# A change to a kernel

A Trainium2 kernel in Tile. Each change is traced through the code before it is run; then its result is given, and at the end why.

## The inputs

From the reference program:

~~~python
kernel_name = 'mk_pixart_seq_d1_seqx_r4_8f379d'
~~~

The reference program's inputs, by name, type and shape:

~~~text
x: float32 [8, 512, 256]
cond_1024: float32 [8, 256]
ctx_1024: float32 [8, 64, 256]
L0_xcond_ln_gamma: float32 [256]
L0_xcond_ln_beta: float32 [256]
L0_xcond_Wq: float32 [256, 256]
L0_xcond_Wk: float32 [256, 256]
L0_xcond_Wv: float32 [256, 256]
L0_xcond_router_W: float32 [768, 3]
L0_xcond_router_b: float32 [3]
L0_xcond_e_w1: float32 [3, 768, 512]
L0_xcond_e_b1: float32 [3, 512]
L0_xcond_e_w2: float32 [3, 512, 256]
L0_xcond_e_b2: float32 [3, 256]
L0_xcond_gate_w1: float32 [768, 256]
L0_xcond_gate_b1: float32 [256]
L0_xcond_gate_w2: float32 [256, 256]
L0_xcond_gate_b2: float32 [256]
L0_xcond_out_w: float32 [256, 256]
L0_xcond_out_b: float32 [256]
~~~

## The kernel

This version passes the check below.

~~~python
from contextlib import ExitStack
import concourse.bass as bass
import concourse.tile as tile
from concourse import mybir
from concourse.masks import make_identity
from concourse._compat import with_exitstack
F32 = mybir.dt.float32
AF = mybir.ActivationFunctionType
ALU = mybir.AluOpType
AX = mybir.AxisListType
PSUM = bass.MemoryType.PSUM
@with_exitstack
def kernel_body(
    ctx: ExitStack,
    tc: tile.TileContext,
    x: bass.AP,
    cond: bass.AP,
    context: bass.AP,
    ln_gamma: bass.AP,
    ln_beta: bass.AP,
    Wq: bass.AP,
    Wk: bass.AP,
    Wv: bass.AP,
    router_W: bass.AP,
    router_b: bass.AP,
    e_w1: bass.AP,
    e_b1: bass.AP,
    e_w2: bass.AP,
    e_b2: bass.AP,
    gate_w1: bass.AP,
    gate_b1: bass.AP,
    gate_w2: bass.AP,
    gate_b2: bass.AP,
    out_w: bass.AP,
    out_b: bass.AP,
    out: bass.AP,
):
    nc = tc.nc
    P = 128
    B, T, H = x.shape
    CT = context.shape[1]
    E, C3, RH = e_w1.shape
    KH = H // P
    NT = T // P
    RC = RH // P
    NE = E * RC
    NCH = NE + H // P
    G0 = E * RH
    R0 = G0 + H
    WC = R0 + E
    SC = CT + E
    LN_EPS = 1e-5
    SCALE = float(H) ** -0.5
    const = ctx.enter_context(tc.tile_pool(name="const", bufs=1))
    setup = ctx.enter_context(tc.tile_pool(name="setup", bufs=2))
    xpool = ctx.enter_context(tc.tile_pool(name="xpool", bufs=4))
    work = ctx.enter_context(tc.tile_pool(name="work", bufs=2))
    hpool = ctx.enter_context(tc.tile_pool(name="hpool", bufs=4))
    ps_h = ctx.enter_context(tc.tile_pool(name="ps_h", bufs=2, space=PSUM))
    ps_m = ctx.enter_context(tc.tile_pool(name="ps_m", bufs=2, space=PSUM))
    ps_o = ctx.enter_context(tc.tile_pool(name="ps_o", bufs=2, space=PSUM))
    def misc(name):
        return ps_m.tile([P, 512], F32, tag="m", name=name)
    x_sb = {}
    def load_x(b):
        x_sb[b] = xpool.tile([P, NT, H], F32, tag="x", name=f"x_{b}")
        nc.sync.dma_start(x_sb[b], x[b].rearrange("(t p) d -> p t d", p=P))
    def rows_of(w):
        return w.rearrange("(k p) n -> p k n", p=P)
    def weight(src, name, eng):
        t = const.tile([P, src.shape[0] // P, src.shape[1]], F32, tag=name, name=name)
        eng.dma_start(t, rows_of(src))
        return t
    ctx_sb = const.tile([P, B * CT // P, H], F32, tag="ctx_sb", name="ctx_sb")
    nc.sync.dma_start(ctx_sb, context.flatten_outer_dims().rearrange("(t p) d -> p t d", p=P))
    load_x(0)
    wv_sb = weight(Wv, "wv_sb", nc.scalar)
    wk_sb = weight(Wk, "wk_sb", nc.scalar)
    wq_sb = weight(Wq, "wq_sb", nc.scalar)
    NR = NE + 3 * KH + E * KH
    rows = const.tile([NR, P], F32, tag="rows", name="rows")
    r = 0
    for src, n in (
        (e_b1.rearrange("e (c p) -> (e c) p", p=P), NE),
        (gate_b1.rearrange("(c p) -> c p", p=P), KH),
        (ln_gamma.rearrange("(c p) -> c p", p=P), KH),
        (ln_beta.rearrange("(c p) -> c p", p=P), KH),
        (e_b2.rearrange("e (c p) -> (e c) p", p=P), E * KH),
    ):
        nc.sync.dma_start(rows[r : r + n, :], src)
        r += n
    cond_sb = const.tile([B, H], F32, tag="cond_sb", name="cond_sb")
    nc.sync.dma_start(cond_sb, cond)
    w1 = const.tile([P, 2 * KH, WC], F32, tag="w1", name="w1")
    for lo in (KH, 0):
        sl = slice(lo * P, (lo + KH) * P)
        for e in range(E):
            nc.gpsimd.dma_start(
                w1[:, lo : lo + KH, e * RH : (e + 1) * RH], rows_of(e_w1[e, sl, :])
            )
        nc.gpsimd.dma_start(w1[:, lo : lo + KH, G0:R0], rows_of(gate_w1[sl, :]))
        nc.gpsimd.dma_start(w1[:, lo : lo + KH, R0:WC], rows_of(router_W[sl, :]))
    anchor = slice(2 * H, 3 * H)
    rwc = const.tile([P, KH, E], F32, tag="rwc", name="rwc")
    nc.scalar.dma_start(rwc, rows_of(router_W[anchor, :]))
    def row_to_all(src, name):
        t = const.tile([P, src.shape[0]], F32, tag=name, name=name)
        nc.scalar.dma_start(t, src.partition_broadcast(P))
        return t
    rb_bc = row_to_all(router_b, "rb_bc")
    gb2_bc = row_to_all(gate_b2, "gb2_bc")
    ob_bc = row_to_all(out_b, "ob_bc")
    ow_sb = weight(out_w, "ow_sb", nc.scalar)
    gw2_sb = weight(gate_w2, "gw2_sb", nc.scalar)
    ident = const.tile([P, P], F32, tag="ident", name="ident")
    make_identity(nc, ident)
    eps_t = const.tile([P, 1], F32, tag="eps_t", name="eps_t")
    nc.vector.memset(eps_t, LN_EPS)
    cols = const.tile([P, NR], F32, tag="cols", name="cols")
    pt = misc("pt_rows")
    nc.tensor.transpose(pt[:, :NR], rows, ident[:NR, :NR])
    nc.vector.tensor_copy(cols, pt[:, :NR])
    b1_c = cols[:, :NCH]
    gamma_c = cols[:, NCH : NCH + KH]
    beta_c = cols[:, NCH + KH : NCH + 2 * KH]
    b2_c = cols[:, NCH + 2 * KH :]
    condT = const.tile([P, KH, B], F32, tag="condT", name="condT")
    pt = misc("pt_cond")
    for k in range(KH):
        nc.tensor.transpose(pt[:, k * B : (k + 1) * B], cond_sb[:, k * P : (k + 1) * P], ident[:B, :B])
    nc.vector.tensor_copy(condT.rearrange("p k b -> p (k b)"), pt[:, : KH * B])
    ctxT = const.tile([P, KH, B * CT], F32, tag="ctxT", name="ctxT")
    for k in range(KH):
        pt = misc(f"pt_ctx_{k}")
        for t in range(B * CT // P):
            nc.tensor.transpose(pt[:, t * P : (t + 1) * P], ctx_sb[:, t, k * P : (k + 1) * P], ident)
        nc.vector.tensor_copy(ctxT[:, k, :], pt)
    wqT = const.tile([P, KH, H], F32, tag="wqT", name="wqT")
    for k in range(KH):
        pt = misc(f"pt_wq_{k}")
        for i in range(KH):
            nc.tensor.transpose(pt[:, i * P : (i + 1) * P], wq_sb[:, i, k * P : (k + 1) * P], ident)
        nc.vector.tensor_copy(wqT[:, k, :], pt[:, :H])
    def project(w_sb, src, evacuate, name):
        for m in range(KH):
            ps = misc(f"ps_{name}_{m}")
            for k in range(KH):
                nc.tensor.matmul(
                    ps[:, : B * CT],
                    w_sb[:, k, m * P : (m + 1) * P],
                    src[:, k, :],
                    start=(k == 0),
                    stop=(k == KH - 1),
                )
            evacuate(m, ps[:, : B * CT])
    vT = const.tile([P, KH, B * CT], F32, tag="vT", name="vT")
    kT = const.tile([P, KH, B * CT], F32, tag="kT", name="kT")
    project(wv_sb, ctxT, lambda m, ps: nc.scalar.copy(vT[:, m, :], ps), "v")
    project(wk_sb, ctxT, lambda m, ps: nc.vector.tensor_copy(kT[:, m, :], ps), "k")
    mr = const.tile([P, KH, B, SC], F32, tag="mr", name="mr")
    def keep_m(m, ps):
        nc.vector.tensor_copy(mr[:, m, :, :CT], ps.rearrange("p (b c) -> p b c", c=CT))
        nc.gpsimd.tensor_copy(
            mr[:, m, :, CT:], w1[:, m, R0:WC].unsqueeze(1).to_broadcast([P, B, E])
        )
    project(wqT, kT, keep_m, "m")
    S = {}
    def normalize(b):
        xb = x_sb[b]
        st = work.tile([P, NT, nc.vector.BN_STATS_DIM], F32, tag="st", name=f"st_{b}")
        mv = work.tile([P, NT, nc.vector.BN_AGGR_DIM], F32, tag="mv", name=f"mv_{b}")
        for t in range(NT):
            nc.vector.bn_stats(st[:, t, :], xb[:, t, :])
            nc.vector.bn_aggr(mv[:, t, :], st[:, t, :])
        sd = work.tile([P, NT], F32, tag="sd", name=f"sd_{b}")
        nc.scalar.activation(sd, mv[:, :, 1], AF.Sqrt, bias=eps_t)
        rstd = work.tile([P, NT], F32, tag="rstd", name=f"rstd_{b}")
        nc.vector.reciprocal(rstd, sd)
        xn = work.tile([P, NT, H], F32, tag="xn", name=f"xn_{b}")
        for t in range(NT):
            nc.vector.tensor_scalar(
                xn[:, t, :], xb[:, t, :], mv[:, t, 0:1], rstd[:, t : t + 1], ALU.subtract, ALU.mult
            )
        S["xn", b] = xn
    def transpose_x(b):
        xn = S.pop(("xn", b))
        nxT = work.tile([P, KH, T], F32, tag="nxT", name=f"nxT_{b}")
        for k in range(KH):
            pt = misc(f"pt_x_{b}_{k}")
            for t in range(NT):
                nc.tensor.transpose(pt[:, t * P : (t + 1) * P], xn[:, t, k * P : (k + 1) * P], ident)
            nc.vector.tensor_scalar(
                nxT[:, k, :], pt, gamma_c[:, k : k + 1], beta_c[:, k : k + 1], ALU.mult, ALU.add
            )
        S["nxT", b] = nxT
    def scores(b):
        nxT = S["nxT", b]
        ps = misc(f"ps_s_{b}")[:, : NT * SC].rearrange("p (t c) -> p t c", c=SC)
        for t in range(NT):
            for k in range(KH):
                nc.tensor.matmul(
                    ps[:, t, :],
                    nxT[:, k, t * P : (t + 1) * P],
                    mr[:, k, b, :],
                    start=(k == 0),
                    stop=(k == KH - 1),
                )
        mx = work.tile([P, NT], F32, tag="mx", name=f"mx_{b}")
        nc.vector.tensor_reduce(mx, ps[:, :, :CT], AX.X, ALU.max)
        nmx = work.tile([P, NT], F32, tag="nmx", name=f"nmx_{b}")
        nc.vector.tensor_scalar_mul(nmx, mx, -SCALE)
        lg = work.tile([P, NT, E], F32, tag="lg", name=f"lg_{b}")
        nc.vector.tensor_tensor(
            lg, ps[:, :, CT:], rbias[:, b, :].unsqueeze(1).to_broadcast([P, NT, E]), ALU.add
        )
        w = work.tile([P, NT, CT], F32, tag="w", name=f"w_{b}")
        sm = work.tile([P, NT], F32, tag="sm", name=f"sm_{b}")
        for t in range(NT):
            nc.scalar.activation(
                w[:, t, :], ps[:, t, :CT], AF.Exp, bias=nmx[:, t : t + 1], scale=SCALE,
                accum_out=sm[:, t : t + 1],
            )
        rs = work.tile([P, NT], F32, tag="rs", name=f"rs_{b}")
        nc.vector.reciprocal(rs, sm)
        nc.vector.tensor_tensor(w, w, rs.unsqueeze(2).to_broadcast([P, NT, CT]), ALU.mult)
        S["w", b], S["lg", b] = w, lg
    def transpose_w(b):
        w = S.pop(("w", b))
        base = (b % 2) * CT
        wT = work.tile([P, T], F32, tag="wT", name=f"wT_{b}")
        pt = misc(f"pt_w_{b}")
        for j in range(NT // 2):
            nc.tensor.transpose(
                pt[:, j * P : (j + 1) * P], w[:, 2 * j : 2 * j + 2, :].rearrange("p t c -> p (t c)"), ident
            )
        for i in range(2):
            nc.vector.tensor_copy(
                wT[base : base + CT, :].rearrange("p (j i t) -> p i j t", i=2, t=P)[:, i],
                pt[i * CT : (i + 1) * CT, : NT // 2 * P].rearrange("p (j t) -> p j t", t=P),
            )
        S["wT", b] = wT
    def router(b):
        wT, vw, lg = S["wT", b], S["vw", b // 2], S.pop(("lg", b))
        base = (b % 2) * CT
        ps = misc(f"ps_r_{b}")[:, : NT * E].rearrange("p (t c) -> p t c", c=E)
        for t in range(NT):
            nc.tensor.matmul(
                ps[:, t, :],
                wT[base : base + CT, t * P : (t + 1) * P],
                vw[base : base + CT, R0:WC],
                start=True,
                stop=True,
            )
        nc.vector.tensor_tensor(lg, ps, lg, ALU.add)
        mx = work.tile([P, NT], F32, tag="rmx", name=f"rmx_{b}")
        nc.vector.tensor_reduce(mx, lg, AX.X, ALU.max)
        nc.vector.tensor_tensor(lg, lg, mx.unsqueeze(2).to_broadcast([P, NT, E]), ALU.subtract)
        ex = work.tile([P, NT, E], F32, tag="ex", name=f"ex_{b}")
        nc.scalar.activation(ex, lg, AF.Exp)
        sm = work.tile([P, NT], F32, tag="rsm", name=f"rsm_{b}")
        nc.vector.tensor_reduce(sm, ex, AX.X, ALU.add)
        rs = work.tile([P, NT], F32, tag="rrs", name=f"rrs_{b}")
        nc.vector.reciprocal(rs, sm)
        pr = work.tile([P, NT, E], F32, tag="pr", name=f"pr_{b}")
        nc.vector.tensor_tensor(pr, ex, rs.unsqueeze(2).to_broadcast([P, NT, E]), ALU.mult)
        S["pr", b] = pr
    def value_weights(j):
        vw = work.tile([P, WC], F32, tag="vw", name=f"vw_{j}")
        for n0 in range(0, WC, 512):
            n1 = min(n0 + 512, WC)
            ps = misc(f"ps_vw_{j}_{n0}")
            for k in range(KH):
                nc.tensor.matmul(
                    ps[:, : n1 - n0],
                    vT[:, k, j * 2 * CT : (j + 1) * 2 * CT],
                    w1[:, KH + k, n0:n1],
                    start=(k == 0),
                    stop=(k == KH - 1),
                )
            nc.vector.tensor_copy(vw[:, n0:n1], ps[:, : n1 - n0])
        S["vw", j] = vw
    abias = const.tile([P, NCH, B], F32, tag="abias", name="abias")
    rbias = const.tile([P, B, E], F32, tag="rbias", name="rbias")
    def anchor_router():
        ps = misc("ps_rb")
        for b in range(B):
            cb = setup.tile([P, KH, P], F32, tag="cb", name=f"cb_{b}")
            nc.gpsimd.tensor_copy(cb, condT[:, :, b : b + 1].to_broadcast([P, KH, P]))
            for k in range(KH):
                nc.tensor.matmul(
                    ps[:, b * E : (b + 1) * E], cb[:, k, :], rwc[:, k, :],
                    start=(k == 0), stop=(k == KH - 1),
                )
        nc.vector.tensor_tensor(
            rbias,
            ps[:, : B * E].rearrange("p (b e) -> p b e", e=E),
            rb_bc.unsqueeze(1).to_broadcast([P, B, E]),
            ALU.add,
        )
    def anchor_first_layer():
        ps = misc("ps_ab")
        for g in range(E + 1):
            src, n = (e_w1[g, anchor, :], RC) if g < E else (gate_w1[anchor, :], KH)
            wa = setup.tile([P, KH, RH], F32, tag="wa", name=f"wa_{g}")
            nc.gpsimd.dma_start(wa[:, :, : n * P], rows_of(src))
            for i in range(n):
                c = g * RC + i
                for k in range(KH):
                    nc.tensor.matmul(
                        ps[:, c * B : (c + 1) * B], wa[:, k, i * P : (i + 1) * P], condT[:, k, :],
                        start=(k == 0), stop=(k == KH - 1),
                    )
        nc.vector.tensor_tensor(
            abias,
            ps[:, : NCH * B].rearrange("p (c b) -> p c b", b=B),
            b1_c.unsqueeze(2).to_broadcast([P, NCH, B]),
            ALU.add,
        )
    w2o = const.tile([P, NE, H], F32, tag="w2o", name="w2o")
    b2o = const.tile([P, E, H], F32, tag="b2o", name="b2o")
    def second_layer(e):
        w2 = setup.tile([P, RC, H], F32, tag="w2", name=f"w2_{e}")
        nc.gpsimd.dma_start(w2, rows_of(e_w2[e]))
        for i in range(RC):
            c = e * RC + i
            pt = misc(f"pt_w2_{c}")
            for k in range(KH):
                nc.tensor.transpose(pt[:, k * P : (k + 1) * P], w2[:, i, k * P : (k + 1) * P], ident)
            w2T = setup.tile([P, KH, P], F32, tag="w2T", name=f"w2T_{c}")
            nc.vector.tensor_copy(w2T.rearrange("p k c -> p (k c)"), pt[:, : KH * P])
            ps = misc(f"ps_w2o_{c}")
            for k in range(KH):
                nc.tensor.matmul(
                    ps[:, :H], w2T[:, k, :], ow_sb[:, k, :], start=(k == 0), stop=(k == KH - 1)
                )
            nc.vector.tensor_copy(w2o[:, c, :], ps[:, :H])
        bb = setup.tile([P, KH, P], F32, tag="cb", name=f"bb_{e}")
        nc.gpsimd.tensor_copy(
            bb, b2_c[:, e * KH : (e + 1) * KH].unsqueeze(2).to_broadcast([P, KH, P])
        )
        ps = misc(f"ps_b2o_{e}")
        for k in range(KH):
            nc.tensor.matmul(ps[:, :H], bb[:, k, :], ow_sb[:, k, :], start=(k == 0), stop=(k == KH - 1))
        nc.vector.tensor_copy(b2o[:, e, :], ps[:, :H])
    def first_layer(b, c):
        nxT, wT, vw = S["nxT", b], S["wT", b], S["vw", b // 2]
        base = (b % 2) * CT
        sl = slice(c * P, (c + 1) * P)
        if c % RC == 0:
            g = c // RC
            S["h", b, g] = hpool.tile([P, RC, T], F32, tag="h", name=f"h_{b}_{g}")
        h = S["h", b, c // RC]
        ps = ps_h.tile([P, T], F32, tag="h", name=f"ps_h_{b}_{c}")
        for k in range(KH):
            nc.tensor.matmul(ps, w1[:, k, sl], nxT[:, k, :], start=(k == 0), stop=False)
        nc.tensor.matmul(
            ps, vw[base : base + CT, sl], wT[base : base + CT, :], start=False, stop=True
        )
        nc.scalar.activation(h[:, c % RC, :], ps, AF.Silu, bias=abias[:, c, b : b + 1])
    def outputs(b, t):
        pr = S["pr", b]
        ts = slice(t * P, (t + 1) * P)
        ps = ps_o.tile([P, E + 1, H], F32, tag="o", name=f"ps_o_{b}_{t}")
        for g in range(E + 1):
            n = RC if g < E else KH
            h = S["h", b, g]
            for i in range(n):
                rhs = w2o[:, g * RC + i, :] if g < E else gw2_sb[:, i, :]
                nc.tensor.matmul(ps[:, g, :], h[:, i, ts], rhs, start=(i == 0), stop=(i == n - 1))
        acc = work.tile([P, H], F32, tag="acc", name=f"acc_{b}_{t}")
        for e in range(E):
            nc.vector.scalar_tensor_tensor(
                acc, b2o[:, e, :], pr[:, t, e : e + 1], acc if e else ob_bc, ALU.mult, ALU.add
            )
        for e in range(E):
            nc.vector.scalar_tensor_tensor(
                acc, ps[:, e, :], pr[:, t, e : e + 1], acc, ALU.mult, ALU.add
            )
        gt = work.tile([P, H], F32, tag="gt", name=f"gt_{b}_{t}")
        nc.vector.tensor_tensor(gt, ps[:, E, :], gb2_bc, ALU.add)
        nc.scalar.activation(gt, gt, AF.Sigmoid)
        nc.vector.tensor_tensor(acc, acc, gt, ALU.mult)
        y = work.tile([P, H], F32, tag="y", name=f"y_{b}_{t}")
        nc.gpsimd.tensor_tensor(y, acc, x_sb[b][:, t, :], ALU.add)
        nc.sync.dma_start(out[b, ts, :], y)
    load_x(1)
    normalize(0)
    transpose_x(0)
    anchor_router()
    scores(0)
    value_weights(0)
    transpose_w(0)
    router(0)
    anchor_first_layer()
    load_x(2)
    for b in range(B):
        after = {}
        if b == 0:
            for e in range(E):
                after.setdefault(4 * e + 3, []).append((second_layer, e))
        if b + 1 < B:
            after.setdefault(0, []).append((normalize, b + 1))
            after.setdefault(2, []).append((transpose_x, b + 1))
            after.setdefault(5, []).append((scores, b + 1))
            if (b + 1) % 2 == 0:
                after.setdefault(7, []).append((value_weights, (b + 1) // 2))
            after.setdefault(9, []).append((transpose_w, b + 1))
            after.setdefault(12, []).append((router, b + 1))
        for c in range(NCH):
            first_layer(b, c)
            for step, arg in after.get(c, ()):
                step(arg)
        for t in range(NT):
            outputs(b, t)
        if b + 3 < B:
            load_x(b + 3)
_INS = ["x", "cond_1024", "ctx_1024"] + [
    "L0_xcond_" + n
    for n in (
        "ln_gamma", "ln_beta", "Wq", "Wk", "Wv", "router_W", "router_b", "e_w1", "e_b1", "e_w2",
        "e_b2", "gate_w1", "gate_b1", "gate_w2", "gate_b2", "out_w", "out_b",
    )
]
_OUTS = [((8, 512, 256), "float32")]
def kernel(**inputs):
    import numpy as _np
    import concourse.bacc as _bacc
    import concourse.tile as _tile
    from concourse import mybir as _mybir
    from concourse.bass_utils import run_bass_kernel_spmd as _run
    nc = _bacc.Bacc("TRN2", target_bir_lowering=False, num_devices=1)
    arrays, args = {}, []
    for name in _INS:
        a = _np.ascontiguousarray(inputs[name])
        arrays[f"in_{name}_dram"] = a
        args.append(nc.dram_tensor(f"in_{name}_dram", a.shape, _mybir.dt.from_np(a.dtype), kind="ExternalInput").ap())
    for i, (shape, dtype) in enumerate(_OUTS):
        dt = _mybir.dt.from_np(_np.dtype(dtype))
        args.append(nc.dram_tensor(f"out_{i}_dram", shape, dt, kind="ExternalOutput").ap())
    with _tile.TileContext(nc) as tc:
        kernel_body(tc, *args)
    r = _run(nc, [arrays], core_ids=[0])
    got = tuple(r.results[0][f"out_{i}_dram"] for i in range(len(_OUTS)))
    return got[0]
~~~

## The check

Each version is built for the chip and then run in the instruction-level simulator with its race detector on. The run must end, and the outputs must be finite and agree with the reference within bounds. A version can fail by a data race, a semaphore race, a deadlock, NaN or inf, wrong values, a read of memory that it has not written, or a refusal by the build. The simulator fills memory that was never written with NaN and refuses most reads of bytes that still belong to an earlier tile. Tile gives a tile its slot at its first write; tiles of one tag take their slots in the order in which the code first writes them, while other ready work may be reordered; a deadlock over slots is found when the kernel is built.

## Change 1, to the kernel above

~~~diff
--- before.py
+++ after.py
@@ -47,36 +47,47 @@
     NCH = NE + H // P
     G0 = E * RH
     R0 = G0 + H
-    WC = R0 + E
     SC = CT + E
+    NP = B // 2
     LN_EPS = 1e-5
     SCALE = float(H) ** -0.5
     const = ctx.enter_context(tc.tile_pool(name="const", bufs=1))
     setup = ctx.enter_context(tc.tile_pool(name="setup", bufs=2))
-    xpool = ctx.enter_context(tc.tile_pool(name="xpool", bufs=4))
+    xpool = ctx.enter_context(tc.tile_pool(name="xpool", bufs=6))
+    npool = ctx.enter_context(tc.tile_pool(name="npool", bufs=4))
     work = ctx.enter_context(tc.tile_pool(name="work", bufs=2))
-    hpool = ctx.enter_context(tc.tile_pool(name="hpool", bufs=4))
-    ps_h = ctx.enter_context(tc.tile_pool(name="ps_h", bufs=2, space=PSUM))
+    hpool = ctx.enter_context(tc.tile_pool(name="hpool", bufs=1))
+    ps_h = ctx.enter_context(tc.tile_pool(name="ps_h", bufs=6, space=PSUM))
     ps_m = ctx.enter_context(tc.tile_pool(name="ps_m", bufs=2, space=PSUM))
-    ps_o = ctx.enter_context(tc.tile_pool(name="ps_o", bufs=2, space=PSUM))
     def misc(name):
         return ps_m.tile([P, 512], F32, tag="m", name=name)
+    def bank(name):
+        return ps_h.tile([P, 512], F32, tag="h", name=name)
+    def h_tile(i, g, name):
+        return hpool.tile([P, RC if g < E else KH, T], F32, tag=f"h{i}{g}", name=name)
     x_sb = {}
     def load_x(b):
         x_sb[b] = xpool.tile([P, NT, H], F32, tag="x", name=f"x_{b}")
         nc.sync.dma_start(x_sb[b], x[b].rearrange("(t p) d -> p t d", p=P))
     def rows_of(w):
         return w.rearrange("(k p) n -> p k n", p=P)
-    def weight(src, name, eng):
-        t = const.tile([P, src.shape[0] // P, src.shape[1]], F32, tag=name, name=name)
-        eng.dma_start(t, rows_of(src))
+    def row_to_all(src, name):
+        t = const.tile([P, src.shape[0]], F32, tag=name, name=name)
+        nc.gpsimd.dma_start(t, src.partition_broadcast(P))
         return t
-    ctx_sb = const.tile([P, B * CT // P, H], F32, tag="ctx_sb", name="ctx_sb")
-    nc.sync.dma_start(ctx_sb, context.flatten_outer_dims().rearrange("(t p) d -> p t d", p=P))
-    load_x(0)
-    wv_sb = weight(Wv, "wv_sb", nc.scalar)
-    wk_sb = weight(Wk, "wk_sb", nc.scalar)
-    wq_sb = weight(Wq, "wq_sb", nc.scalar)
+    NX = B * CT // P
+    scr = h_tile(1, 2, "scr_ctx").rearrange("p r t -> p (r t)")
+    ctx_sb = scr[:, : NX * H].rearrange("p (t d) -> p t d", d=H)
+    ctxT = scr[:, NX * H : NX * H + KH * B * CT].rearrange("p (k c) -> p k c", c=B * CT)
+    scr = h_tile(1, 1, "scr_w").rearrange("p r t -> p (r t)")
+    wk_sb, wq_sb, wqT, wv_sb = (
+        scr[:, i * KH * H : (i + 1) * KH * H].rearrange("p (k n) -> p k n", n=H) for i in range(4)
+    )
+    scr = h_tile(0, 2, "scr_k").rearrange("p r t -> p (r t)")
+    kT = scr[:, : KH * B * CT].rearrange("p (k c) -> p k c", c=B * CT)
+    rwb = scr[:, KH * B * CT : KH * B * CT + KH * E * P].rearrange("p (k e q) -> p k e q", e=E, q=P)
+    scr = h_tile(0, 1, "scr_r").rearrange("p r t -> p (r t)")
+    rab = scr[:, : KH * E * P].rearrange("p (k e q) -> p k e q", e=E, q=P)
     NR = NE + 3 * KH + E * KH
     rows = const.tile([NR, P], F32, tag="rows", name="rows")
     r = 0
@@ -87,83 +98,155 @@
         (ln_beta.rearrange("(c p) -> c p", p=P), KH),
         (e_b2.rearrange("e (c p) -> (e c) p", p=P), E * KH),
     ):
-        nc.sync.dma_start(rows[r : r + n, :], src)
+        nc.gpsimd.dma_start(rows[r : r + n, :], src)
         r += n
     cond_sb = const.tile([B, H], F32, tag="cond_sb", name="cond_sb")
-    nc.sync.dma_start(cond_sb, cond)
-    w1 = const.tile([P, 2 * KH, WC], F32, tag="w1", name="w1")
-    for lo in (KH, 0):
-        sl = slice(lo * P, (lo + KH) * P)
-        for e in range(E):
-            nc.gpsimd.dma_start(
-                w1[:, lo : lo + KH, e * RH : (e + 1) * RH], rows_of(e_w1[e, sl, :])
-            )
-        nc.gpsimd.dma_start(w1[:, lo : lo + KH, G0:R0], rows_of(gate_w1[sl, :]))
-        nc.gpsimd.dma_start(w1[:, lo : lo + KH, R0:WC], rows_of(router_W[sl, :]))
+    nc.gpsimd.dma_start(cond_sb, cond)
     anchor = slice(2 * H, 3 * H)
-    rwc = const.tile([P, KH, E], F32, tag="rwc", name="rwc")
-    nc.scalar.dma_start(rwc, rows_of(router_W[anchor, :]))
-    def row_to_all(src, name):
-        t = const.tile([P, src.shape[0]], F32, tag=name, name=name)
-        nc.scalar.dma_start(t, src.partition_broadcast(P))
-        return t
+    rw = const.tile([P, 3 * KH, E], F32, tag="rw", name="rw")
+    nc.gpsimd.dma_start(rw, rows_of(router_W))
     rb_bc = row_to_all(router_b, "rb_bc")
+    nc.sync.dma_start(ctx_sb, context.flatten_outer_dims().rearrange("(t p) d -> p t d", p=P))
+    nc.scalar.dma_start(wk_sb, rows_of(Wk))
+    nc.scalar.dma_start(wq_sb, rows_of(Wq))
+    load_x(0)
+    load_x(1)
+    nc.scalar.dma_start(wv_sb, rows_of(Wv))
+    w1 = const.tile([P, 2 * KH, R0], F32, tag="w1", name="w1")
+    wa = {}
+    def load_first(g):
+        src, n = (e_w1[g], RH) if g < E else (gate_w1, H)
+        cs = slice(g * RH, g * RH + n)
+        nc.scalar.dma_start(w1[:, KH:, cs], rows_of(src[H : 2 * H, :]))
+        nc.sync.dma_start(w1[:, :KH, cs], rows_of(src[:H, :]))
+        wa[g] = setup.tile([P, KH, RH], F32, tag="wl", name=f"wa_{g}")
+        nc.scalar.dma_start(wa[g][:, :, :n], rows_of(src[anchor, :]))
+    load_first(0)
+    load_first(1)
     gb2_bc = row_to_all(gate_b2, "gb2_bc")
     ob_bc = row_to_all(out_b, "ob_bc")
-    ow_sb = weight(out_w, "ow_sb", nc.scalar)
-    gw2_sb = weight(gate_w2, "gw2_sb", nc.scalar)
     ident = const.tile([P, P], F32, tag="ident", name="ident")
     make_identity(nc, ident)
     eps_t = const.tile([P, 1], F32, tag="eps_t", name="eps_t")
     nc.vector.memset(eps_t, LN_EPS)
     cols = const.tile([P, NR], F32, tag="cols", name="cols")
-    pt = misc("pt_rows")
-    nc.tensor.transpose(pt[:, :NR], rows, ident[:NR, :NR])
-    nc.vector.tensor_copy(cols, pt[:, :NR])
     b1_c = cols[:, :NCH]
     gamma_c = cols[:, NCH : NCH + KH]
     beta_c = cols[:, NCH + KH : NCH + 2 * KH]
     b2_c = cols[:, NCH + 2 * KH :]
     condT = const.tile([P, KH, B], F32, tag="condT", name="condT")
-    pt = misc("pt_cond")
-    for k in range(KH):
-        nc.tensor.transpose(pt[:, k * B : (k + 1) * B], cond_sb[:, k * P : (k + 1) * P], ident[:B, :B])
-    nc.vector.tensor_copy(condT.rearrange("p k b -> p (k b)"), pt[:, : KH * B])
-    ctxT = const.tile([P, KH, B * CT], F32, tag="ctxT", name="ctxT")
-    for k in range(KH):
-        pt = misc(f"pt_ctx_{k}")
-        for t in range(B * CT // P):
-            nc.tensor.transpose(pt[:, t * P : (t + 1) * P], ctx_sb[:, t, k * P : (k + 1) * P], ident)
-        nc.vector.tensor_copy(ctxT[:, k, :], pt)
-    wqT = const.tile([P, KH, H], F32, tag="wqT", name="wqT")
-    for k in range(KH):
-        pt = misc(f"pt_wq_{k}")
-        for i in range(KH):
-            nc.tensor.transpose(pt[:, i * P : (i + 1) * P], wq_sb[:, i, k * P : (k + 1) * P], ident)
-        nc.vector.tensor_copy(wqT[:, k, :], pt[:, :H])
+    def small_transposes():
+        pt = bank("pt_rows")
+        nc.tensor.transpose(pt[:, :NR], rows, ident[:NR, :NR])
+        nc.vector.tensor_copy(cols, pt[:, :NR])
+        pt = bank("pt_cond")
+        for k in range(KH):
+            nc.tensor.transpose(
+                pt[:, k * B : (k + 1) * B], cond_sb[:, k * P : (k + 1) * P], ident[:B, :B]
+            )
+        nc.vector.tensor_copy(condT.rearrange("p k b -> p (k b)"), pt[:, : KH * B])
+    def context_transposes():
+        for k in range(KH):
+            pt = bank(f"pt_ctx_{k}")
+            for t in range(NX):
+                nc.tensor.transpose(
+                    pt[:, t * P : (t + 1) * P], ctx_sb[:, t, k * P : (k + 1) * P], ident
+                )
+            (nc.scalar.copy if k else nc.vector.tensor_copy)(ctxT[:, k, :], pt)
+    def wq_transposes():
+        pt = bank("pt_wq")
+        for k in range(KH):
+            for i in range(KH):
+                nc.tensor.transpose(
+                    pt[:, k * H + i * P : k * H + (i + 1) * P], wq_sb[:, i, k * P : (k + 1) * P], ident
+                )
+        nc.scalar.copy(wqT.rearrange("p k n -> p (k n)"), pt)
+    vT = const.tile([P, KH, B * CT], F32, tag="vT", name="vT")
+    mr = const.tile([P, KH, B, SC], F32, tag="mr", name="mr")
     def project(w_sb, src, evacuate, name):
         for m in range(KH):
-            ps = misc(f"ps_{name}_{m}")
+            ps = bank(f"ps_{name}_{m}")
             for k in range(KH):
                 nc.tensor.matmul(
-                    ps[:, : B * CT],
-                    w_sb[:, k, m * P : (m + 1) * P],
-                    src[:, k, :],
-                    start=(k == 0),
-                    stop=(k == KH - 1),
-                )
-            evacuate(m, ps[:, : B * CT])
-    vT = const.tile([P, KH, B * CT], F32, tag="vT", name="vT")
-    kT = const.tile([P, KH, B * CT], F32, tag="kT", name="kT")
-    project(wv_sb, ctxT, lambda m, ps: nc.scalar.copy(vT[:, m, :], ps), "v")
-    project(wk_sb, ctxT, lambda m, ps: nc.vector.tensor_copy(kT[:, m, :], ps), "k")
-    mr = const.tile([P, KH, B, SC], F32, tag="mr", name="mr")
+                    ps, w_sb[:, k, m * P : (m + 1) * P], src[:, k, :], start=(k == 0), stop=(k == KH - 1)
+                )
+            evacuate(m, ps)
     def keep_m(m, ps):
         nc.vector.tensor_copy(mr[:, m, :, :CT], ps.rearrange("p (b c) -> p b c", c=CT))
         nc.gpsimd.tensor_copy(
-            mr[:, m, :, CT:], w1[:, m, R0:WC].unsqueeze(1).to_broadcast([P, B, E])
+            mr[:, m, :, CT:], rw[:, m, :].unsqueeze(1).to_broadcast([P, B, E])
         )
-    project(wqT, kT, keep_m, "m")
+    rbias = const.tile([P, B, E], F32, tag="rbias", name="rbias")
+    vr = const.tile([P, B, E, CT], F32, tag="vr", name="vr")
+    def router_setup():
+        nc.gpsimd.tensor_copy(rab, rw[:, 2 * KH :, :].unsqueeze(3).to_broadcast([P, KH, E, P]))
+        nc.gpsimd.tensor_copy(rwb, rw[:, KH : 2 * KH, :].unsqueeze(3).to_broadcast([P, KH, E, P]))
+        ps = bank("ps_rb")
+        for e in range(E):
+            for k in range(KH):
+                nc.tensor.matmul(
+                    ps[:, e * B : (e + 1) * B], rab[:, k, e, :], condT[:, k, :],
+                    start=(k == 0), stop=(k == KH - 1),
+                )
+        for e in range(E):
+            nc.vector.tensor_scalar(
+                rbias[:, :, e], ps[:, e * B : (e + 1) * B], rb_bc[:, e : e + 1], None, ALU.add
+            )
+        for e in range(E):
+            ps = bank(f"ps_vr_{e}")
+            for k in range(KH):
+                nc.tensor.matmul(ps, rwb[:, k, e, :], vT[:, k, :], start=(k == 0), stop=(k == KH - 1))
+            nc.vector.tensor_copy(vr[:, :, e, :], ps.rearrange("p (b c) -> p b c", c=CT))
+    abias = const.tile([P, NCH, B], F32, tag="abias", name="abias")
+    def anchor_first_layer(g):
+        n = RC if g < E else KH
+        ps = misc(f"ps_ab_{g}")
+        for i in range(n):
+            for k in range(KH):
+                nc.tensor.matmul(
+                    ps[:, i * B : (i + 1) * B], wa[g][:, k, i * P : (i + 1) * P], condT[:, k, :],
+                    start=(k == 0), stop=(k == KH - 1),
+                )
+        cs = slice(g * RC, g * RC + n)
+        nc.vector.tensor_tensor(
+            abias[:, cs, :],
+            ps[:, : n * B].rearrange("p (c b) -> p c b", b=B),
+            b1_c[:, cs].unsqueeze(2).to_broadcast([P, n, B]),
+            ALU.add,
+        )
+    w2o = const.tile([P, NE, H], F32, tag="w2o", name="w2o")
+    b2o = const.tile([P, E, H], F32, tag="b2o", name="b2o")
+    w2 = {}
+    def load_second(e):
+        w2[e] = setup.tile([P, RC, H], F32, tag="wl", name=f"w2_{e}")
+        nc.sync.dma_start(w2[e], rows_of(e_w2[e]))
+    def second_layer(e):
+        w2T = setup.tile([P, KH, RH], F32, tag="w2T", name=f"w2T_{e}")
+        for k in range(KH):
+            pt = misc(f"pt_w2_{e}_{k}")
+            for i in range(RC):
+                nc.tensor.transpose(
+                    pt[:, i * P : (i + 1) * P], w2[e][:, i, k * P : (k + 1) * P], ident
+                )
+            nc.vector.tensor_copy(w2T[:, k, :], pt)
+        for i in range(0, RC, 2):
+            ps = misc(f"ps_w2o_{e}_{i}")
+            for d in range(2):
+                for k in range(KH):
+                    nc.tensor.matmul(
+                        ps[:, d * H : (d + 1) * H], w2T[:, k, (i + d) * P : (i + d + 1) * P], ow_sb[:, k, :],
+                        start=(k == 0), stop=(k == KH - 1),
+                    )
+            c = e * RC + i
+            nc.vector.tensor_copy(w2o[:, c : c + 2, :].rearrange("p c n -> p (c n)"), ps)
+        bb = setup.tile([P, KH, P], F32, tag="bb", name=f"bb_{e}")
+        nc.gpsimd.tensor_copy(
+            bb, b2_c[:, e * KH : (e + 1) * KH].unsqueeze(2).to_broadcast([P, KH, P])
+        )
+        ps = misc(f"ps_b2o_{e}")
+        for k in range(KH):
+            nc.tensor.matmul(ps[:, :H], bb[:, k, :], ow_sb[:, k, :], start=(k == 0), stop=(k == KH - 1))
+        nc.vector.tensor_copy(b2o[:, e, :], ps[:, :H])
     S = {}
     def normalize(b):
         xb = x_sb[b]
@@ -184,7 +267,7 @@
         S["xn", b] = xn
     def transpose_x(b):
         xn = S.pop(("xn", b))
-        nxT = work.tile([P, KH, T], F32, tag="nxT", name=f"nxT_{b}")
+        nxT = npool.tile([P, KH, T], F32, tag="nxT", name=f"nxT_{b}")
         for k in range(KH):
             pt = misc(f"pt_x_{b}_{k}")
             for t in range(NT):
@@ -194,7 +277,10 @@
             )
         S["nxT", b] = nxT
     def scores(b):
-        nxT = S["nxT", b]
+        nxT, j, i = S["nxT", b], b // 2, b % 2
+        if i == 0:
+            S["w", j] = work.tile([P, NT, 2, CT], F32, tag="w", name=f"w_{j}")
+        w = S["w", j][:, :, i, :]
         ps = misc(f"ps_s_{b}")[:, : NT * SC].rearrange("p (t c) -> p t c", c=SC)
         for t in range(NT):
             for k in range(KH):
@@ -213,7 +299,6 @@
         nc.vector.tensor_tensor(
             lg, ps[:, :, CT:], rbias[:, b, :].unsqueeze(1).to_broadcast([P, NT, E]), ALU.add
         )
-        w = work.tile([P, NT, CT], F32, tag="w", name=f"w_{b}")
         sm = work.tile([P, NT], F32, tag="sm", name=f"sm_{b}")
         for t in range(NT):
             nc.scalar.activation(
@@ -223,35 +308,30 @@
         rs = work.tile([P, NT], F32, tag="rs", name=f"rs_{b}")
         nc.vector.reciprocal(rs, sm)
         nc.vector.tensor_tensor(w, w, rs.unsqueeze(2).to_broadcast([P, NT, CT]), ALU.mult)
-        S["w", b], S["lg", b] = w, lg
-    def transpose_w(b):
-        w = S.pop(("w", b))
-        base = (b % 2) * CT
-        wT = work.tile([P, T], F32, tag="wT", name=f"wT_{b}")
-        pt = misc(f"pt_w_{b}")
-        for j in range(NT // 2):
+        S["lg", b] = lg
+    def transpose_w(j):
+        w = S["w", j]
+        wT = work.tile([P, T], F32, tag="wT", name=f"wT_{j}")
+        pt = misc(f"pt_w_{j}")
+        for t in range(NT):
             nc.tensor.transpose(
-                pt[:, j * P : (j + 1) * P], w[:, 2 * j : 2 * j + 2, :].rearrange("p t c -> p (t c)"), ident
-            )
-        for i in range(2):
-            nc.vector.tensor_copy(
-                wT[base : base + CT, :].rearrange("p (j i t) -> p i j t", i=2, t=P)[:, i],
-                pt[i * CT : (i + 1) * CT, : NT // 2 * P].rearrange("p (j t) -> p j t", t=P),
-            )
-        S["wT", b] = wT
+                pt[:, t * P : (t + 1) * P], w[:, t, :, :].rearrange("p i c -> p (i c)"), ident
+            )
+        nc.vector.tensor_copy(wT, pt)
+        S["wT", j] = wT
     def router(b):
-        wT, vw, lg = S["wT", b], S["vw", b // 2], S.pop(("lg", b))
-        base = (b % 2) * CT
-        ps = misc(f"ps_r_{b}")[:, : NT * E].rearrange("p (t c) -> p t c", c=E)
-        for t in range(NT):
-            nc.tensor.matmul(
-                ps[:, t, :],
-                wT[base : base + CT, t * P : (t + 1) * P],
-                vw[base : base + CT, R0:WC],
-                start=True,
-                stop=True,
-            )
-        nc.vector.tensor_tensor(lg, ps, lg, ALU.add)
+        j, i = b // 2, b % 2
+        w, lg = S["w", j][:, :, i, :], S.pop(("lg", b))
+        pv = work.tile([P, NT, E, CT], F32, tag="pv", name=f"pv_{b}")
+        nc.vector.tensor_tensor(
+            pv,
+            w.unsqueeze(2).to_broadcast([P, NT, E, CT]),
+            vr[:, b, :, :].unsqueeze(1).to_broadcast([P, NT, E, CT]),
+            ALU.mult,
+        )
+        le = work.tile([P, NT, E], F32, tag="le", name=f"le_{b}")
+        nc.vector.tensor_reduce(le, pv, AX.X, ALU.add)
+        nc.vector.tensor_tensor(lg, le, lg, ALU.add)
         mx = work.tile([P, NT], F32, tag="rmx", name=f"rmx_{b}")
         nc.vector.tensor_reduce(mx, lg, AX.X, ALU.max)
         nc.vector.tensor_tensor(lg, lg, mx.unsqueeze(2).to_broadcast([P, NT, E]), ALU.subtract)
@@ -261,112 +341,58 @@
         nc.vector.tensor_reduce(sm, ex, AX.X, ALU.add)
         rs = work.tile([P, NT], F32, tag="rrs", name=f"rrs_{b}")
         nc.vector.reciprocal(rs, sm)
-        pr = work.tile([P, NT, E], F32, tag="pr", name=f"pr_{b}")
+        pr = npool.tile([P, NT, E], F32, tag="pr", name=f"pr_{b}")
         nc.vector.tensor_tensor(pr, ex, rs.unsqueeze(2).to_broadcast([P, NT, E]), ALU.mult)
         S["pr", b] = pr
-    def value_weights(j):
-        vw = work.tile([P, WC], F32, tag="vw", name=f"vw_{j}")
-        for n0 in range(0, WC, 512):
-            n1 = min(n0 + 512, WC)
-            ps = misc(f"ps_vw_{j}_{n0}")
+    def value_weights(j, g):
+        if g == 0:
+            S["vw", j] = work.tile([P, R0], F32, tag="vw", name=f"vw_{j}")
+        vw = S["vw", j]
+        n0, n1 = g * RH, min((g + 1) * RH, R0)
+        ps = misc(f"ps_vw_{j}_{g}")
+        for k in range(KH):
+            nc.tensor.matmul(
+                ps[:, : n1 - n0],
+                vT[:, k, j * 2 * CT : (j + 1) * 2 * CT],
+                w1[:, KH + k, n0:n1],
+                start=(k == 0),
+                stop=(k == KH - 1),
+            )
+        nc.vector.tensor_copy(vw[:, n0:n1], ps[:, : n1 - n0])
+    def first_layer(j, c0):
+        wT, vw = S["wT", j], S["vw", j]
+        g = c0 // RC
+        if c0 % RC == 0:
+            for i in range(2):
+                S["h", i, g] = h_tile(i, g, f"h_{2 * j + i}_{g}")
+        cs = [(c, i) for c in (c0, c0 + 1) for i in range(2)]
+        ps = {(c, i): bank(f"ps_h_{2 * j + i}_{c}") for c, i in cs}
+        for c, i in cs:
+            half = slice(i * CT, (i + 1) * CT)
+            nc.tensor.matmul(
+                ps[c, i], vw[half, c * P : (c + 1) * P], wT[half, :], start=True, stop=False
+            )
+        for c, i in cs:
+            b = 2 * j + i
             for k in range(KH):
                 nc.tensor.matmul(
-                    ps[:, : n1 - n0],
-                    vT[:, k, j * 2 * CT : (j + 1) * 2 * CT],
-                    w1[:, KH + k, n0:n1],
-                    start=(k == 0),
-                    stop=(k == KH - 1),
-                )
-            nc.vector.tensor_copy(vw[:, n0:n1], ps[:, : n1 - n0])
-        S["vw", j] = vw
-    abias = const.tile([P, NCH, B], F32, tag="abias", name="abias")
-    rbias = const.tile([P, B, E], F32, tag="rbias", name="rbias")
-    def anchor_router():
-        ps = misc("ps_rb")
-        for b in range(B):
-            cb = setup.tile([P, KH, P], F32, tag="cb", name=f"cb_{b}")
-            nc.gpsimd.tensor_copy(cb, condT[:, :, b : b + 1].to_broadcast([P, KH, P]))
-            for k in range(KH):
-                nc.tensor.matmul(
-                    ps[:, b * E : (b + 1) * E], cb[:, k, :], rwc[:, k, :],
-                    start=(k == 0), stop=(k == KH - 1),
-                )
-        nc.vector.tensor_tensor(
-            rbias,
-            ps[:, : B * E].rearrange("p (b e) -> p b e", e=E),
-            rb_bc.unsqueeze(1).to_broadcast([P, B, E]),
-            ALU.add,
-        )
-    def anchor_first_layer():
-        ps = misc("ps_ab")
-        for g in range(E + 1):
-            src, n = (e_w1[g, anchor, :], RC) if g < E else (gate_w1[anchor, :], KH)
-            wa = setup.tile([P, KH, RH], F32, tag="wa", name=f"wa_{g}")
-            nc.gpsimd.dma_start(wa[:, :, : n * P], rows_of(src))
-            for i in range(n):
-                c = g * RC + i
-                for k in range(KH):
-                    nc.tensor.matmul(
-                        ps[:, c * B : (c + 1) * B], wa[:, k, i * P : (i + 1) * P], condT[:, k, :],
-                        start=(k == 0), stop=(k == KH - 1),
-                    )
-        nc.vector.tensor_tensor(
-            abias,
-            ps[:, : NCH * B].rearrange("p (c b) -> p c b", b=B),
-            b1_c.unsqueeze(2).to_broadcast([P, NCH, B]),
-            ALU.add,
-        )
-    w2o = const.tile([P, NE, H], F32, tag="w2o", name="w2o")
-    b2o = const.tile([P, E, H], F32, tag="b2o", name="b2o")
-    def second_layer(e):
-        w2 = setup.tile([P, RC, H], F32, tag="w2", name=f"w2_{e}")
-        nc.gpsimd.dma_start(w2, rows_of(e_w2[e]))
-        for i in range(RC):
-            c = e * RC + i
-            pt = misc(f"pt_w2_{c}")
-            for k in range(KH):
-                nc.tensor.transpose(pt[:, k * P : (k + 1) * P], w2[:, i, k * P : (k + 1) * P], ident)
-            w2T = setup.tile([P, KH, P], F32, tag="w2T", name=f"w2T_{c}")
-            nc.vector.tensor_copy(w2T.rearrange("p k c -> p (k c)"), pt[:, : KH * P])
-            ps = misc(f"ps_w2o_{c}")
-            for k in range(KH):
-                nc.tensor.matmul(
-                    ps[:, :H], w2T[:, k, :], ow_sb[:, k, :], start=(k == 0), stop=(k == KH - 1)
-                )
-            nc.vector.tensor_copy(w2o[:, c, :], ps[:, :H])
-        bb = setup.tile([P, KH, P], F32, tag="cb", name=f"bb_{e}")
-        nc.gpsimd.tensor_copy(
-            bb, b2_c[:, e * KH : (e + 1) * KH].unsqueeze(2).to_broadcast([P, KH, P])
-        )
-        ps = misc(f"ps_b2o_{e}")
-        for k in range(KH):
-            nc.tensor.matmul(ps[:, :H], bb[:, k, :], ow_sb[:, k, :], start=(k == 0), stop=(k == KH - 1))
-        nc.vector.tensor_copy(b2o[:, e, :], ps[:, :H])
-    def first_layer(b, c):
-        nxT, wT, vw = S["nxT", b], S["wT", b], S["vw", b // 2]
-        base = (b % 2) * CT
-        sl = slice(c * P, (c + 1) * P)
-        if c % RC == 0:
-            g = c // RC
-            S["h", b, g] = hpool.tile([P, RC, T], F32, tag="h", name=f"h_{b}_{g}")
-        h = S["h", b, c // RC]
-        ps = ps_h.tile([P, T], F32, tag="h", name=f"ps_h_{b}_{c}")
-        for k in range(KH):
-            nc.tensor.matmul(ps, w1[:, k, sl], nxT[:, k, :], start=(k == 0), stop=False)
-        nc.tensor.matmul(
-            ps, vw[base : base + CT, sl], wT[base : base + CT, :], start=False, stop=True
-        )
-        nc.scalar.activation(h[:, c % RC, :], ps, AF.Silu, bias=abias[:, c, b : b + 1])
+                    ps[c, i], w1[:, k, c * P : (c + 1) * P], S["nxT", b][:, k, :],
+                    start=False, stop=(k == KH - 1),
+                )
+            nc.scalar.activation(
+                S["h", i, g][:, c % RC, :], ps[c, i], AF.Silu, bias=abias[:, c, b : b + 1]
+            )
     def outputs(b, t):
-        pr = S["pr", b]
+        pr, i = S["pr", b], b % 2
         ts = slice(t * P, (t + 1) * P)
-        ps = ps_o.tile([P, E + 1, H], F32, tag="o", name=f"ps_o_{b}_{t}")
+        po = [bank(f"ps_o_{b}_{t}_{d}") for d in range(2)]
         for g in range(E + 1):
             n = RC if g < E else KH
-            h = S["h", b, g]
-            for i in range(n):
-                rhs = w2o[:, g * RC + i, :] if g < E else gw2_sb[:, i, :]
-                nc.tensor.matmul(ps[:, g, :], h[:, i, ts], rhs, start=(i == 0), stop=(i == n - 1))
+            h = S["h", i, g]
+            out_g = po[g // 2][:, g % 2 * H : (g % 2 + 1) * H]
+            for q in range(n):
+                rhs = w2o[:, g * RC + q, :] if g < E else gw2_sb[:, q, :]
+                nc.tensor.matmul(out_g, h[:, q, ts], rhs, start=(q == 0), stop=(q == n - 1))
         acc = work.tile([P, H], F32, tag="acc", name=f"acc_{b}_{t}")
         for e in range(E):
             nc.vector.scalar_tensor_tensor(
@@ -374,46 +400,74 @@
             )
         for e in range(E):
             nc.vector.scalar_tensor_tensor(
-                acc, ps[:, e, :], pr[:, t, e : e + 1], acc, ALU.mult, ALU.add
+                acc, po[e // 2][:, e % 2 * H : (e % 2 + 1) * H], pr[:, t, e : e + 1], acc,
+                ALU.mult, ALU.add,
             )
         gt = work.tile([P, H], F32, tag="gt", name=f"gt_{b}_{t}")
-        nc.vector.tensor_tensor(gt, ps[:, E, :], gb2_bc, ALU.add)
+        nc.vector.tensor_tensor(gt, po[1][:, H:], gb2_bc, ALU.add)
         nc.scalar.activation(gt, gt, AF.Sigmoid)
         nc.vector.tensor_tensor(acc, acc, gt, ALU.mult)
         y = work.tile([P, H], F32, tag="y", name=f"y_{b}_{t}")
         nc.gpsimd.tensor_tensor(y, acc, x_sb[b][:, t, :], ALU.add)
         nc.sync.dma_start(out[b, ts, :], y)
-    load_x(1)
-    normalize(0)
-    transpose_x(0)
-    anchor_router()
-    scores(0)
-    value_weights(0)
-    transpose_w(0)
-    router(0)
-    anchor_first_layer()
-    load_x(2)
-    for b in range(B):
-        after = {}
-        if b == 0:
-            for e in range(E):
-                after.setdefault(4 * e + 3, []).append((second_layer, e))
-        if b + 1 < B:
-            after.setdefault(0, []).append((normalize, b + 1))
-            after.setdefault(2, []).append((transpose_x, b + 1))
-            after.setdefault(5, []).append((scores, b + 1))
-            if (b + 1) % 2 == 0:
-                after.setdefault(7, []).append((value_weights, (b + 1) // 2))
-            after.setdefault(9, []).append((transpose_w, b + 1))
-            after.setdefault(12, []).append((router, b + 1))
-        for c in range(NCH):
-            first_layer(b, c)
-            for step, arg in after.get(c, ()):
-                step(arg)
-        for t in range(NT):
-            outputs(b, t)
-        if b + 3 < B:
-            load_x(b + 3)
+    ow_sb = const.tile([P, KH, H], F32, tag="ow_sb", name="ow_sb")
+    gw2_sb = const.tile([P, KH, H], F32, tag="gw2_sb", name="gw2_sb")
+    with tc.manual_schedule(engines={mybir.EngineType.PE}):
+        context_transposes()
+        wq_transposes()
+        project(wk_sb, ctxT, lambda m, ps: nc.scalar.copy(kT[:, m, :], ps), "k")
+        small_transposes()
+        normalize(0)
+        transpose_x(0)
+        project(wqT, kT, keep_m, "m")
+        normalize(1)
+        transpose_x(1)
+        scores(0)
+        scores(1)
+        project(wv_sb, ctxT, lambda m, ps: nc.scalar.copy(vT[:, m, :], ps), "v")
+        router_setup()
+        value_weights(0, 0)
+        transpose_w(0)
+        router(0)
+        router(1)
+        anchor_first_layer(0)
+        load_first(2)
+        load_first(3)
+        nc.sync.dma_start(ow_sb, rows_of(out_w))
+        nc.sync.dma_start(gw2_sb, rows_of(gate_w2))
+        for j in range(NP):
+            after = {}
+            def behind(n, *step):
+                after.setdefault(n, []).append(step)
+            if j == 0:
+                for n, g in enumerate((1, 2, 3)):
+                    behind(2 * n, value_weights, 0, g)
+                    behind(2 * n, anchor_first_layer, g)
+                for e in range(E):
+                    behind(2 * e, load_second, e)
+                    behind(2 * e + 1 if e < E - 1 else 6, second_layer, e)
+            if j + 1 < NP:
+                b0 = 2 * j + 2
+                behind(0, load_x, b0)
+                behind(0, load_x, b0 + 1)
+                behind(1, normalize, b0)
+                behind(2, normalize, b0 + 1)
+                behind(2, transpose_x, b0)
+                behind(3, transpose_x, b0 + 1)
+                behind(4, scores, b0)
+                behind(4, scores, b0 + 1)
+                for g in range(E + 1):
+                    behind(5 + g // 2, value_weights, j + 1, g)
+                behind(6, transpose_w, j + 1)
+                behind(6, router, b0)
+                behind(6, router, b0 + 1)
+            for n in range(NCH // 2):
+                first_layer(j, 2 * n)
+                for step, *args in after.get(n, ()):
+                    step(*args)
+            for i in range(2):
+                for t in range(NT):
+                    outputs(2 * j + i, t)
 _INS = ["x", "cond_1024", "ctx_1024"] + [
     "L0_xcond_" + n
     for n in (
~~~

### Trace

1. The hunks in order.
 - Constants and pools: `WC` dropped, `NP = B // 2` added. xpool goes 4→6, new npool has 4, hpool 4→1 with tags `h{i}{g}`, ps_h 2→6, and ps_o is gone.
 - Setup: ctx_sb, ctxT, wk, wq, wqT, wv, kT, rwb and rab become views of four h tiles. Small loads move to gpsimd, and `rw` replaces `rwc`.
 - `load_first(g)` writes w1 and `wa[g]`, tag `wl`, 2 slots. `load_second(e)` writes `w2[e]`, also tag `wl`.
 - Setup transposes move to `bank()`; new `router_setup`, `vr`; `anchor_first_layer(g)` per group; `second_layer` batched.
 - scores, transpose_w, router, value_weights and first_layer work on pairs of batches. outputs uses two banks.
 - Main part: PE under `tc.manual_schedule`, with hooks at `behind(n, ...)`.

2. Shapes. `po[1][:, H:]` as gate output gives E = 3. `w2T[:, k, :]` filled from a 512-wide pt gives RH = 512, RC = 4. So NE = 12, NCH = 14, R0 = 1792, KH = 2, NT = 4. `vT[:, m, :]` filled from a 512-wide bank gives B*CT = 512, CT = 64. SC = 67, NR = 24, NX = 4. Hooks run at n = 0..6.

3. Do the scratch views fit? scr_ctx: 1024 + 1024 = 2048 floats of 2048. scr_w: 4 × 512 = 2048. scr_k: 1024 + 768. scr_r: 768. All are inside `[P, 4, 512]`, and their last readers (project v, router_setup) stand before `first_layer(0, 4)`, which writes h01 and h11. This closes.

4. PSUM: ps_h 6 × one 2 KiB bank plus ps_m 2 × one bank is 8 banks of 8. first_layer takes 4 banks, outputs 2 per call. In outputs, g = 0 and g = 1 share a bank, but group 0 ends with `stop=(q == n - 1)` before group 1 starts, and VectorE reads afterwards. Clearing bits does not clear data, as the Trainium skill's PSUM page states, so group 0's sums survive. In `pt_wq`, transposes accumulate nothing. This closes.

5. SBUF growth is large: four full-size x or nxT slots net, two more h-sized slots' worth in hpool and beyond. The sum per partition, in bytes:
 - const: w1 4·1792·4 = 28672; w2o 12288; vr 8·3·64·4 = 6144; mr 2·8·67·4 = 4288; vT 4096; b2o 3072; ow_sb 2048; gw2_sb 2048; cond_sb, gb2_bc, ob_bc 3072; rows and ident 1024; abias 448; rw, rb_bc, eps, cols, condT, rbias about 344. Together 67544.
 - setup: wl 2·4096, w2T 2·4096, bb 2·1024 = 18432.
 - xpool: 6·4096 = 24576.
 - npool: nxT 4·4096 = 16384, pr 4·48 = 192, so 16576.
 - work, two slots: xn 4096, w 2048, wT 2048, pv 3072, vw 7168, acc, gt and y 3072 = 21504, so 43008. The small tags add about 1 KiB: about 44000.
 - hpool: six tags of 8192 = 49152, h03 and h13 4096 each = 8192, so 57344.
 Total about 228500.

6. Against what limit? The Trainium skill's SBUF page gives 224 KiB active, less 16 KiB of DMA-descriptor scratch, about 208 KiB usable on trn2: 212992. The total exceeds it by about 15500 bytes. It would fit only under the full 229376, by under 1 KiB. gpsimd DMAs are still issued (`nc.gpsimd.dma_start(rows[r : r + n, :], src)`), so the descriptor scratch is in use.

7. Is the total overcounted? Every pool is entered on `ctx` and stays open to the end, and slots are shared only within a tag. The `h{i}{g}` tags are eight distinct tags. The same sum for the kernel before gives const about 82000, setup 20480, xpool 16384, work about 44200, hpool 32768: about 195900, inside 212992. So the method agrees with a build that fits, and the change adds about 32 KiB.

8. Tag `wl`, two slots. First writes in code order: wa_0, wa_1, wa_2, wa_3, w2_0, w2_1, w2_2. wa_2 follows `anchor_first_layer(0)`, before the loop. wa_3 needs wa_1 released by `anchor_first_layer(1)` at n = 0. That is reachable.

9. Can w2_0 get a slot in time? `behind(2 * e, load_second, e)` puts its load at n = 0; it needs wa_2 or wa_3 released. `behind(2 * n, anchor_first_layer, g)` with n = 1, g = 2 puts wa_2's last reader at n = 2, and wa_3's at n = 4. But `behind(2 * e + 1 ..., second_layer, e)` puts second_layer(0) at n = 1, and it reads `w2[e][:, i, ...]` on PE.

10. Could PE run anchor_first_layer(2) first? PE is in manual order, and also pt_w2_0_0 and ps_ab_2 share tag `m`, whose first writes follow code order. So second_layer(0) waits for w2_0, w2_0 waits for anchor_first_layer(2), and that waits behind second_layer(0). This is a cycle over slots on any schedule: a second fault, found when slots are scheduled.

11. Remaining places. `nc.vector.tensor_tensor` in router has w and vr in SBUF, both from partition 0, so the start quadrants agree. rab and rwb copies are SBUF on gpsimd. `vw[half]` and `wT[half]` both start at partition 0 or 64. xpool: x_2 and x_3 use free slots, and x_6 waits for x_0, released by outputs of pair 0. nxT has four slots for two pairs. w reused per pair with two slots. mr's gpsimd copy reads rw, loaded earlier. These close.

12. Weighing. Both faults are build-time and independent of timing. The pools demand about 223 KiB where about 208 KiB is usable; placing the pools comes ahead of running out of `wl` slots partway through scheduling. If the whole 224 KiB were usable, the cycle of steps 9 and 10 would be met as a deadlock. The forecast is a refusal for space, with the slot deadlock the close alternative.

Verdict before the run: the build refuses it (chance of passing: 3 in 100).

### Result

The version was refused by the build.

~~~text
ValueError: Not enough space for pool "hpool" with 56 kb per partition, max_allocated=0 in MemoryType.SB. There was 40.375 kb per partition left
  Pool allocated at kernel.py:59
  line 495, in kernel: kernel_body(tc, *args)
~~~

## Trying a fix

Steps 5 to 7 found it: "hpool" asks 56 KiB where 40.375 KiB remain, so 15.625 KiB must go. Dropping spare slots of x, `w2T`, `pv` and `bb` frees 16 KiB and keeps pairing. Steps 9 and 10's `wl` cycle also needs `second_layer` moved behind the releasing readers.

~~~diff
--- before.py
+++ after.py
@@ -54,5 +54,5 @@
     const = ctx.enter_context(tc.tile_pool(name="const", bufs=1))
     setup = ctx.enter_context(tc.tile_pool(name="setup", bufs=2))
-    xpool = ctx.enter_context(tc.tile_pool(name="xpool", bufs=6))
+    xpool = ctx.enter_context(tc.tile_pool(name="xpool", bufs=4))
     npool = ctx.enter_context(tc.tile_pool(name="npool", bufs=4))
     work = ctx.enter_context(tc.tile_pool(name="work", bufs=2))
@@ -222,5 +222,5 @@
         nc.sync.dma_start(w2[e], rows_of(e_w2[e]))
     def second_layer(e):
-        w2T = setup.tile([P, KH, RH], F32, tag="w2T", name=f"w2T_{e}")
+        w2T = const.tile([P, KH, RH], F32, tag="w2T", name=f"w2T_{e}")
         for k in range(KH):
             pt = misc(f"pt_w2_{e}_{k}")
@@ -240,5 +240,5 @@
             c = e * RC + i
             nc.vector.tensor_copy(w2o[:, c : c + 2, :].rearrange("p c n -> p (c n)"), ps)
-        bb = setup.tile([P, KH, P], F32, tag="bb", name=f"bb_{e}")
+        bb = const.tile([P, KH, P], F32, tag="bb", name=f"bb_{e}")
         nc.gpsimd.tensor_copy(
             bb, b2_c[:, e * KH : (e + 1) * KH].unsqueeze(2).to_broadcast([P, KH, P])
@@ -323,5 +323,5 @@
         j, i = b // 2, b % 2
         w, lg = S["w", j][:, :, i, :], S.pop(("lg", b))
-        pv = work.tile([P, NT, E, CT], F32, tag="pv", name=f"pv_{b}")
+        pv = const.tile([P, NT, E, CT], F32, tag="pv", name=f"pv_{b}")
         nc.vector.tensor_tensor(
             pv,
@@ -446,5 +446,5 @@
                 for e in range(E):
                     behind(2 * e, load_second, e)
-                    behind(2 * e + 1 if e < E - 1 else 6, second_layer, e)
+                    behind(min(2 * e + 3, 6), second_layer, e)
             if j + 1 < NP:
                 b0 = 2 * j + 2
~~~

Two x slots free 8192 bytes, one `w2T` 4096, one `pv` 3072 and one `bb` 1024: 16384 against 16000 short, leaving 384. Four x slots still hold two pairs. `second_layer` at n = 3, 5, 6 follows the readers that release `wl`. The single slots add waits, all on earlier readers. The thin margin is plain arithmetic; a race or deadlock hidden until now is the main risk. Chance of passing: 77 in 100.

The patched version read memory that it had not written, or went out of bounds.

~~~text
RuntimeError: Attempt to read data for sbuf tensor rbias_127 (id: 27) accessed memory that's uninitialized
~~~

### A second try, on top of the first

The first fault is gone: the build places the pools and finds no slot deadlock; an order fault that the space refusal hid now shows. The message says a read of `rbias` met uninitialized memory. Its only writer is the `nc.vector.tensor_scalar` loop in `router_setup()`, and its only reader the `lg` addition in `scores(b)`. The change's main part calls `scores(0)` and `scores(1)` ahead of `router_setup()`, whereas the kernel before called `anchor_router()` first. A read traced ahead of any write has no writer to wait for. A repair has to put the writer first. `router_setup()` also reads `vT`, so `project(wv_sb, ...)` must precede it; both use only earlier data. Moving the two scores calls behind them supplies this without splitting a function. Step 11 looked at this region without this order.

~~~diff
--- before.py
+++ after.py
@@ -423,8 +423,8 @@
         normalize(1)
         transpose_x(1)
+        project(wv_sb, ctxT, lambda m, ps: nc.scalar.copy(vT[:, m, :], ps), "v")
+        router_setup()
         scores(0)
         scores(1)
-        project(wv_sb, ctxT, lambda m, ps: nc.scalar.copy(vT[:, m, :], ps), "v")
-        router_setup()
         value_weights(0, 0)
         transpose_w(0)
~~~

`rbias` is now written before both early calls, and later calls come after them. The same check of `cols`, `condT`, `mr`, `vr`, `abias`, `vw`, `w2o` and `b2o` finds every writer ahead of its readers. No tile is added, so the 384 bytes of margin stay. PE's order changes, but `transpose_w(0)` and the routers still follow the scores. A race that the failed run did not reach is the remaining risk. Chance of passing: 85 in 100.

The patched version passed the check.

The patched version, not run on a chip, passes: the patch cures the space fault and the `rbias` order for the check. No run tested the `second_layer` move alone, so the `wl` cycle stays an argument from the code. Given up are two x slots and the second `w2T`, `pv` and `bb` slots; the early scores now follow `project(wv_sb, ...)` too. Splitting `router_setup()` so that its `rbias` half runs first would spare that.

## Why change 1 failed

A pool must fit in what the pools still open before it leave. The message states this; the size of about 208 KiB usable comes from the Trainium skill's page "SBUF — State Buffer". Every pool is entered on `ctx`, so none is released earlier. Before the change, `h` rotated through four slots of one tag, and the whole sum stayed inside the limit.

The first try's run shows a second fault of the change, which turns on another rule: a read is ordered behind a write only if the code has already made that write. With no write ahead of it, the read has nothing to wait for, and memory never written is NaN in the simulator.

On a chip. The build refuses this version, so no program exists and nothing reaches a chip.

The trace in hindsight. Steps 5 and 6 decided the first refusal: their excess of about 15500 bytes stands against 16000 by the message, and the 57344 for `hpool` is exact.

Step 5 is false in "two more h-sized slots' worth in hpool": 57344 less 32768 is 24576, three slots. Step 1 is false where it has scores and router work on pairs: `scores(b)` and `router(b)` still take one batch, and only the tile `w` is shared by a pair.

The result confirms that space is met first. The slot cycle of steps 9 and 10 holds by the code, but no run showed it: the first try removed it together with the space fault.

The trace missed one fault, which the first try's run showed: step 11 closes the remaining places without comparing the calls of `scores(0)` and `router_setup()`.

To carry over. When a change raises `bufs`, adds tags or enlarges tiles, add up all open SBUF pools in bytes against about 208 KiB per partition. When setup steps are reordered, check that each tile such as `rbias` is written before its first read.
